# A change to a kernel

A Trainium2 kernel in raw Bass. Each change is traced through the code before it is run; then its result is given, and at the end why.

## The inputs

From the reference program:

~~~python
kernel_name = 'mk_flamingo_gated_d4_seqx_r8_5fb62d'
~~~

The reference program's inputs, by name, type and shape:

~~~text
x: float32 [4, 256, 256]
itok_BxS_13_99985: int32 [4, 256]
ctx_2048: float32 [4, 256, 256]
mask_Bx1xSxS_fk0: float32 [4, 1, 256, 256]
g_xattn: float32 [4]
g_ffn: float32 [4]
L0_ffn_gate_w: float32 [32, 256]
L0_ffn_Wg: float32 [32, 256, 96]
L0_ffn_Wu: float32 [32, 256, 96]
L0_ffn_Wd: float32 [32, 96, 256]
L0_ffn_cWg: float32 [16, 256, 128]
L0_ffn_cWu: float32 [16, 256, 128]
L0_ffn_cWd: float32 [16, 128, 256]
L1_xattn_Wq: float32 [256, 256]
L1_xattn_bq: float32 [256]
L1_xattn_Wkv: float32 [256, 512]
L1_xattn_bkv: float32 [512]
L1_xattn_Wp: float32 [256, 256]
L1_xattn_bp: float32 [256]
L1_ffn_gate_weight: float32 [128, 256]
L1_ffn_gate_up_proj: float32 [48, 192, 256]
L1_ffn_down_proj: float32 [48, 256, 96]
L1_ffn_old_to_new: int32 [128]
L2_xattn_Wq: float32 [256, 256]
L2_xattn_Wk: float32 [256, 256]
L2_xattn_Wv: float32 [256, 256]
L2_xattn_Wo: float32 [256, 256]
L2_xattn_gate: float32 [1, 32, 1, 1]
L2_ffn_gate_w: float32 [2, 256]
L2_ffn_w_gate: float32 [2, 1024, 256]
L2_ffn_w_up: float32 [2, 1024, 256]
L2_ffn_w_down: float32 [2, 256, 1024]
L3_ffn_w_gate: float32 [256, 8]
L3_ffn_w_gate_up: float32 [8, 256, 256]
L3_ffn_w_down: float32 [8, 128, 256]
L3_ffn_w_sh_gate_up: float32 [256, 1024]
L3_ffn_w_sh_down: float32 [512, 256]
~~~

## The kernel

This version passes the check below. Parts that the changes do not touch are left out, as marked.

~~~python
from contextlib import ExitStack
import numpy as np
import concourse.bass as bass
from concourse import mybir
F32 = mybir.dt.float32
F16 = mybir.dt.float16
I16 = mybir.dt.int16
I32 = mybir.dt.int32
ALU = mybir.AluOpType
ACT = mybir.ActivationFunctionType
AX = mybir.AxisListType
RMAX = bass.bass_isa.ReduceOp.max
P = 128
D = 256
KT = D // P
B, S = 4, 256
T = B * S
NT = T // P
HALF = 512
LAYERS = 8
# ... lines 21 to 25 left out
EXPERTS = {0: [2] * 4, 5: [8] * 2, 7: [1] * 8 + [4]}
# ... lines 27 to 30 left out
XT_ORDER = [0, 1, 2, 3, 4, 5, 7]
PRODUCTS = {0: 1, 1: 2, 3: 2, 5: 2, 7: 2}
ROUTER = {1: (0, 32, 4), 3: (32, 128, 8), 5: (160, 2, 1), 7: (162, 8, 2)}
# ... lines 34 to 38 left out
XS = 16.0
# ... lines 40 to 45 left out
CW = 1.0 / (CS * WS)
# ... lines 47 to 79 left out
def build(nc, w_blocks, w_router, w_attn, x_in, ctxt, tok_ids, mask, g_all, l2_bias_rows, l2_bias_v,
          l4_gate, o2n_col, o2n_row, k_sel, k_rope, k_ident, k_ident16, k_tri, k_iota, out):
    ctx = ExitStack()
    with ctx:
# ... lines 84 to 88 left out
        bank = [s2_all[:, i, :] for i in range(6)]
# ... lines 90 to 95 left out
        xt_hi = sb("xt_hi", [P, KT, T], F16)
        xt_lo = sb("xt_lo", [P, KT, T], F16)
# ... lines 98 to 122 left out
        moments = sb("moments", [P, NT, 2])
        std = sb("std", [P, NT])
        rstd = sb("rstd", [P, NT])
        eps = sb("eps", [P, 1])
# ... lines 127 to 133 left out
        small = sb("small", [P, 8, P])
# ... lines 135 to 226 left out
        ln_var = sem("ln_var")
        ln_std = sem("ln_std")
        ln_xn = sem("ln_xn")
        xt_ps = sem("xt_ps")
        xt_h = sem("xt_h")
        xt_l = sem("xt_l")
# ... lines 233 to 304 left out
        G = {}
# ... lines 306 to 315 left out
        def expert_of(l, blk):
            done = 0
            for e, n in enumerate(EXPERTS[l]):
# ... lines 319 to 321 left out
        def emptied(l, e, h):
            earlier = sum(len(EXPERTS[m]) for m in EXPERTS if m < l)
# ... lines 324 to 326 left out
        resident = [("c", k, slice(0, T)) for k in range(KT)] + \
                   [("aw", k, slice(h * (AWN // 2), (h + 1) * (AWN // 2))) for k in range(KT) for h in range(2)] + \
                   [("rw", k, slice(0, ROUTER_COLS)) for k in range(KT)]
# ... lines 330 to 335 left out
        def _(sp):
            def weight_block(n, j):
                sp.dma_start(w_in[:, j, :], w_blocks[n]).then_inc(w_land[j], 16)
            sp.dma_start(x[:, :, :], x_in).then_inc(s_x, 16)
            sp.dma_start(ident[:, :], k_ident).then_inc(s_first, 16)
            sp.dma_start(ident16[:, :], k_ident16).then_inc(s_first, 16)
            sp.dma_start(ids_i[:, :], tok_ids).then_inc(s_first, 16)
            sp.dma_start(g_raw[:, :], g_all.partition_broadcast(P)).then_inc(s_first, 16)
            for j in range(RING):
                weight_block(j, j)
            sp.dma_start(ctxf, ctxt).then_inc(s_const, 16)
            for k in range(4):
                c = slice(k * (AWN // 4), (k + 1) * (AWN // 4))
                sp.dma_start(awf[:, :, c], w_attn[:, :, c]).then_inc(s_const, 16)
            sp.dma_start(rwf, w_router).then_inc(s_const, 16)
            sp.dma_start(bias_rows[:, :, :].rearrange("p a d -> p (a d)"), l2_bias_rows.partition_broadcast(P)
                         ).then_inc(s_const, 16)
            sp.dma_start(bias_v[:, :], l2_bias_v).then_inc(s_const, 16)
            sp.dma_start(rope[:, :, :, :], k_rope).then_inc(s_const, 16)
            sp.dma_start(gate4[:, :], l4_gate.partition_broadcast(P)).then_inc(s_const, 16)
            def weight_blocks(it0, it1):
                with sp.Fori(it0, it1) as it:
                    for j in range(RING):
                        sp.wait_ge(w_split, it * RING + (j + 1 - RING))
                        sp.dma_start(w_in[:, j, :], w_blocks[bass.ds(it * RING + j, 1)].rearrange("a p n -> (a p) n")
                                     ).then_inc(w_land[j], 16)
            def turn_probabilities2():
                for n in range(L2_ALL):
                    sp.wait_ge(G[2, "exp"], n + 1)
                    if n >= P2T_BUFS:
                        sp.wait_ge(G[2, "pv"], n + 1 - P2T_BUFS)
                    sp.dma_start(p2_t[n % P2T_BUFS].rearrange("p (k q) -> p k q", k=NT), p2_f[n % P2_BUFS],
                                 transpose=True).then_inc(p2_turned[n % P2_BUFS], 16)
            def turn_heads4(g, kind):
# ... lines 370 to 372 left out
                sp.wait_ge(staged, g + 1)
                if g > 1:
                    sp.wait_ge(G[4, "s"], (g - 1) * L4_UNITS)
                if g > 1 and kind == 2:
                    sp.wait_ge(a4_as, (g - 1) * L4_UNITS)
                sp.dma_start(dst.rearrange("p (t q) -> p t q", t=NT), src.rearrange("p t h c -> p (t h c)"),
                             transpose=True).then_inc(done, 16)
            def turn_queries4(m):
                g, b = m // B, m % B
                sp.wait_ge(a4_amax, m + 1)
                if m > 1:
                    sp.wait_ge(a4_as, (m - 1) * HPG)
                sp.dma_start(q2_t[m % 2].rearrange("p (t q) -> p t q", t=2),
                             staging[0][g % 2][:, 2 * b:2 * b + 2, :, :].rearrange("p t h c -> p (t h c)"),
                             transpose=True).then_inc(a4_q2t[m % 2], 16)
            def turn_probabilities4():
                for kind in (2, 1, 0):
                    turn_heads4(0, kind)
                for n in range(L4_ALL):
                    g, u = n // L4_UNITS, n % L4_UNITS
                    sp.wait_ge(a4_lo, n + 1)
                    if n >= P4T_BUFS:
                        sp.wait_ge(G[4, "pv"], n + 1 - P4T_BUFS)
                    sp.dma_start(p4_t[n % P4T_BUFS].rearrange("p (k q) -> p k q", k=NT), p4_hl[n % HL_BUFS],
# ... lines 397 to 402 left out
            weight_blocks(1, attn2_it)
            turn_probabilities2()
# ... lines 405 to 411 stand in the diff
        def _(pool):
            n_own = [0]
            def split(blk, j, l):
# ... lines 415 to 419 left out
                nc.gpsimd.tensor_tensor(lo, w, hi, ALU.subtract).then_inc(w_split, 1)
# ... lines 421 to 438 left out
            def attention2():
# ... lines 440 to 442 left out
                def stage(g, s, peeled):
# ... lines 444 to 457 left out
                    nc.gpsimd.tensor_tensor(k_st[:, :, :, 16:32], kv, k_st[:, :, :, 0:16], ALU.subtract)
# ... lines 459 to 467 left out
            def attention4():
                def stage_keys(g, kind, part):
                    s, c = g % 2, slice(g * 32, g * 32 + 32)
# ... lines 471 to 477 left out
                    if part == 1:
                        n_pieces[0] += 2
                        pool.wait_ge(a4_piece, n_pieces[0])
                        nc.gpsimd.tensor_tensor(dst[:, :, :, 8:16], v, dst[:, :, :, 0:8], ALU.subtract).then_inc(done, 1)
                def stage_queries(g, part):
                    s, c = g % 2, slice(g * 32, g * 32 + 32)
# ... lines 484 to 492 left out
                    if part == 1:
                        n_pieces[0] += 2
                        pool.wait_ge(a4_piece, n_pieces[0])
                        nc.gpsimd.tensor_tensor(dst[:, :, :, 16:24], v, dst[:, :, :, 0:8], ALU.subtract).then_inc(a4_qst, 1)
                def stage_values(g, part):
                    s, c = g % 2, slice(g * 32, g * 32 + 32)
# ... lines 499 to 514 left out
                    if part == 2:
# ... lines 516 to 522 left out
                        nc.gpsimd.tensor_tensor(hl[1], st, hl[0], ALU.subtract).then_inc(a4_vst, 1)
                def low_part(n):
# ... lines 525 to 528 left out
                    nc.gpsimd.tensor_copy(hl[:, 0:HALF], p).then_inc(a4_hi, 1)
                    pool.wait_ge(a4_hi, n + 1)
                    nc.gpsimd.tensor_tensor(hl[:, HALF:2 * HALF], p, hl[:, 0:HALF], ALU.subtract).then_inc(a4_lo, 1)
                def adapter_maximum(m):
# ... lines 533 to 535 left out
                    src = small[:, 0, c:c + 8].rearrange("p (t h) -> p t h", t=2).unsqueeze(3)
# ... lines 537 to 544 left out
                    nc.gpsimd.tensor_tensor(dst[:, :, :, 25:26], amax_f.unsqueeze(3), dst[:, :, :, 24:25], ALU.subtract
# ... lines 546 to 587 left out
            for l in range(NLAYERS):
# ... lines 589 to 598 left out
        def _(pe):
            def mm3(outp, pairs, first=True, last=True):
                steps = [(a, c) for a, b, c, d in pairs] + [(a, d) for a, b, c, d in pairs] + \
                        [(b, c) for a, b, c, d in pairs]
                for n, (lhs, rhs) in enumerate(steps):
# ... lines 604 to 619 stand in the diff
                c0, ne, _ = ROUTER[l]
                for i in range(NT):
                    pairs = [(*x_tile(i)[k], rw_hi[:, k, c0:c0 + ne], rw_lo[:, k, c0:c0 + ne]) for k in range(KT)]
                    m = mm3(bank[(6 if l in EXPERTS else 4) + i // 4][:, (i % 4) * P:(i % 4) * P + ne], pairs)
                m.then_inc(s_logit, 1)
            def transpose_weights(l):
                f = SELECTED.index(l)
# ... lines 627 to 636 left out
            def map_experts():
                pe.wait_ge(m_oldc, 1)
                for i in range(NT):
                    t = slice(i * P, (i + 1) * P)
                    c = slice(i * KEPT, (i + 1) * KEPT)
# ... lines 642 to 646 left out
                for i in range(NT):
                    c = slice(i * KEPT, (i + 1) * KEPT)
# ... lines 649 to 652 left out
            def ffn(l):
                first, blocks = FFN[l]
                it0, it1 = first // RING, (first + blocks) // RING
                def gate_up(it, k, fresh):
                    s, h = k // 2, k % 2
                    if k % 2 == 0:
                        pe.wait_ge(w_split, it * RING + (k // 2 + 1))
                    if not fresh:
                        pe.wait_ge(s_hid, it * UNITS + (k - 1))
                    for a in range(PRODUCTS[l]):
                        pairs = [(w_hi[:, s, (2 * a + kk) * P:(2 * a + kk + 1) * P],
                                  w_lo[:, s, (2 * a + kk) * P:(2 * a + kk + 1) * P],
                                  xt_hi[:, kk, h * HALF:(h + 1) * HALF],
                                  xt_lo[:, kk, h * HALF:(h + 1) * HALF]) for kk in range(KT)]
                        m = mm3(bank[2 * h + a][:, :], pairs)
                    m.then_inc(s_gu, 1)
                def combine(it, k):
# ... lines 670 to 673 left out
                    nc.tensor.matmul(bank[2 * h + 2 - PRODUCTS[l]][:, :], w, cwt[:, h * HALF:(h + 1) * HALF],
# ... lines 675 to 684 left out
                gate_up(it0, 0, True)
                if l == 3:
                    turn_experts()
                    gate_up(it0, 1, True)
                    map_experts()
                transpose_weights(l)
                if l != 3:
                    gate_up(it0, 1, True)
                pe.wait_ge(s_sel, 16 * (SELECTED.index(l) + 1))
                pe.wait_ge(s_cwt, SELECTED.index(l) + 1)
# ... lines 695 to 697 left out
                def iteration(it, is_first, is_last):
                    for k in range(UNITS):
                        if k + 1 < UNITS:
                            if not (is_first and k == 0):
                                gate_up(it, k + 1, False)
                        elif not is_last:
                            gate_up(it + 1, 0, False)
# ... lines 705 to 715 left out
            def ffn_out(l):
                first, blocks = FFN[l]
                halves = 2 * blocks
                def gate_up(n):
                    blk, h = first + n // 2, n % 2
                    s = blk % RING
                    if h == 0:
                        pe.wait_ge(w_split, blk + 1)
                    if n > 1:
                        pe.wait_ge(s_hid, 2 * first + n - 1)
                    for a in range(PRODUCTS[l]):
                        pairs = [(w_hi[:, s, (2 * a + kk) * P:(2 * a + kk + 1) * P],
                                  w_lo[:, s, (2 * a + kk) * P:(2 * a + kk + 1) * P],
                                  xt_hi[:, kk, h * HALF:(h + 1) * HALF],
                                  xt_lo[:, kk, h * HALF:(h + 1) * HALF]) for kk in range(KT)]
                        m = mm3(bank[2 * h + a][:, :], pairs)
                    m.then_inc(s_gu, 1)
                def down(n):
# ... lines 734 to 739 left out
                    if n == 1 and l in ROUTER:
                        pe.wait_ge(s_lgr, {5: 1, 7: 2}[l])
                    for t in range(4):
                        i = 4 * h + t
                        pair = (hid_hi[:, h, t * P:(t + 1) * P], hid_lo[:, h, t * P:(t + 1) * P],
# ... lines 745 to 754 stand in the diff
                    down(n - 1)
                down(halves - 1)
            def c_tile(i):
                return [(c_hi[:, k, i * P:(i + 1) * P], c_lo[:, k, i * P:(i + 1) * P]) for k in range(KT)]
            def project(tile, bank0, name, done, copied=None):
                w0 = AW_COLS[name]
                for i in range(NT):
                    if copied is not None and i % 2 == 0:
                        pe.wait_ge(copied, i // 2 + 1)
                    pairs = [(*tile(i)[k], aw_hi[:, k, w0:w0 + D], aw_lo[:, k, w0:w0 + D]) for k in range(KT)]
# ... lines 765 to 777 left out
            def context2():
                project(c_tile, 0, "l2k", a2_k)
                w0 = AW_COLS["l2v"]
                for b in range(4):
                    c, h = b // 2, b % 2
                    pairs = [(aw_hi[:, k, w0 + c * P:w0 + (c + 1) * P], aw_lo[:, k, w0 + c * P:w0 + (c + 1) * P],
                              c_hi[:, k, h * HALF:(h + 1) * HALF], c_lo[:, k, h * HALF:(h + 1) * HALF])
                             for k in range(KT)]
# ... lines 786 to 793 left out
            def attention2():
                project(x_tile, 0, "l2q", a2_q)
                pe.wait_ge(a2_vi, 1)
                for i in range(NT):
                    for c in range(KT):
# ... lines 799 to 813 left out
                def scores(n):
# ... lines 815 to 818 left out
                    for h in range(2):
                        m = nc.tensor.matmul(bank[2 * (n % S2_BUFS) + h][:, :], turned[s][0][r:r + 32, i * P:(i + 1) * P],
                                             turned[s][1][r:r + 32, h * HALF:(h + 1) * HALF], start=True, stop=True)
# ... lines 822 to 850 left out
            def attention4():
# ... lines 852 to 871 left out
                def values(n):
# ... lines 873 to 880 left out
                    for h in range(2):
                        head = 2 * pair + h
                        v = slice(head * VC, (head + 1) * VC)
                        c = ((i % (NT // 2)) * HPG + head) * VC
                        pairs = []
                        for k in range(2):
                            w = (2 * h + k) * P
                            pairs.append((p4_t[n % P4T_BUFS][:, w:w + P], p4_t[n % P4T_BUFS][:, HALF + w:HALF + w + P],
# ... lines 889 to 905 left out
                def adapter_values(k):
                    m, head = k // HPG, k % HPG
                    s, b = m // B % 2, m % B
                    v = slice(head * VC, (head + 1) * VC)
# ... lines 910 to 913 left out
                    for qt in range(2):
# ... lines 915 to 923 left out
                        else:
                            hl = pa_hl[n_split(k) % AHL_BUFS]
                            pairs = []
                            for kt in range(2):
                                w = kt * S + qt * P
                                pairs.append((hl[:, w:w + P], hl[:, HALF + w:HALF + w + P],
# ... lines 930 to 946 left out
            def fp8_gemm():
                for h in range(2):
                    pe.wait_ge(f6_xq, h + 1)
                    for k in range(KT):
# ... lines 951 to 956 left out
                    for i in range(4 * h, 4 * h + 4):
                        b = i // 2
                        for k in range(KT):
                            m = nc.tensor.matmul(bank[i][:, k * D:(k + 1) * D], xt_hi[:, k, i * P:(i + 1) * P],
# ... lines 961 to 963 left out
            pe.wait_ge(s_first, 16 * FIRST_LOADS)
            pe.wait_ge(s_setup, 1)
# ... lines 966 to 972 stand in the diff
                if l == 1:
                    context2()
# ... lines 975 to 978 left out
                if l in EXPERTS:
# ... lines 980 to 983 left out
                    attention4()
                if l == 6:
# ... lines 986 to 999 stand in the diff
                ne = ROUTER[l][1]
                act.wait_ge(s_rexp_in, n + 1)
                nc.scalar.activation(expo[:, :, 0:ne], expo[:, :, 0:ne], ACT.Exp).then_inc(s_rexp, 1)
            def ffn(l):
                f = SELECTED.index(l)
# ... lines 1005 to 1029 left out
            def ffn_out(l):
# ... lines 1031 to 1045 left out
                if l == 5:
                    act.dma_start(ctx6.rearrange("p (k t) -> p k t", k=KT), ctxt).then_inc(f6_ctx, 16)
                for n in range(halves):
# ... lines 1049 to 1055 stand in the diff
                            act.wait_ge(s_const, 16 * LOADS)
                        src, hi, lo, scale = resident_part(n)
                        nc.scalar.activation(hi, src, ACT.Copy, scale=scale).then_inc(s_setup_act, 1)
            def output_projection(l):
                for b in range(4):
                    act.wait_ge(G[l, "ot"], b + 1)
                    k, c = b // 2, slice((b % 2) * HALF, (b % 2 + 1) * HALF)
                    nc.scalar.activation(xt_hi[:, k, c], bank[b][:, :], ACT.Identity,
                                         scale=small[:, 3, 64 + k:65 + k] if l == 2 else CS).then_inc(G[l, "oh"], 1)
# ... lines 1065 to 1069 left out
            def context2():
# ... lines 1071 to 1074 left out
                for b in range(4):
                    act.wait_ge(a2_v, b + 1)
                    c, h = b // 2, b % 2
                    nc.scalar.activation(vt[:, c, h * HALF:(h + 1) * HALF], bank[b][:, :], ACT.Identity,
                                         bias=bias_v[:, c:c + 1], scale=CW).then_inc(a2_vt, 1)
            def attention2():
# ... lines 1081 to 1090 left out
                for n in range(L2_ALL):
# ... lines 1092 to 1096 left out
                    nc.scalar.activation(p2[n % P2_BUFS], s2[n % S2_BUFS], ACT.Exp,
                                         bias=small[:, 1, s * L2_UNITS + v:s * L2_UNITS + v + 1],
                                         scale=scale_g[s][:, 0, i, h:h + 1],
                                         accum_out=small[:, 2, s * L2_UNITS + v:s * L2_UNITS + v + 1]
# ... lines 1101 to 1104 left out
            def attention4():
                act.wait_ge(ln_xn, 4 * NT + 1)
# ... lines 1107 to 1117 left out
                def adapter_exponential(k):
# ... lines 1119 to 1125 left out
                    else:
# ... lines 1127 to 1129 left out
                        nc.scalar.activation(pa_hl[j % AHL_BUFS][:, 0:HALF], bank[4 + k % 2][:, :], ACT.Exp, scale=1.0 / KS)
                        nc.scalar.activation(bank[4 + k % 2][:, :], bank[4 + k % 2][:, :], ACT.Exp, scale=1.0 / KS
                                             ).then_inc(a4_ahi, 1)
                def exp_bias(n):
                    c = n // L4_UNITS % 2 * 64 + 2 * (n % L4_UNITS)
                    act.wait_ge(G[4, "chain"], n + 1)
                    nc.scalar.activation(small[:, 1, c:c + 2], small[:, 0, c:c + 2], ACT.Identity, scale=-1.0,
                                         bias=ln_ps[:, :]).then_inc(G[4, "nb"], 1)
                exp_bias(0)
                for n in range(L4_ALL + ADAPTER_LAG):
                    if n < L4_ALL:
# ... lines 1141 to 1144 left out
                        for h in range(2):
                            c = g % 2 * 64 + 2 * u + h
                            m = nc.scalar.activation(p4[n % P4_BUFS][:, h, :], masked[:, n % 2, h, :], ACT.Exp,
                                                     bias=small[:, 1, c:c + 1], scale=1.0)
# ... lines 1149 to 1154 left out
            def fp8_gemm():
                act.wait_ge(ln_xn, 6 * NT + 1)
                for h in range(2):
                    act.wait_ge(f6_tp, h + 1)
                    for k in range(KT):
                        m = nc.scalar.activation(xt_hi[:, k, h * HALF:(h + 1) * HALF], bank16[4 + 2 * h + k][:, 0:HALF],
                                                 ACT.Copy)
                    m.then_inc(f6_tc, 1)
            def selector_load(l):
# ... lines 1164 to 1170 stand in the diff
                if l in SELECTED:
                    selector_load(l)
                if l == 3:
                    act.wait_ge(ln_xn, 3 * NT + 1)
                    act.dma_start(o2n_r, o2n_row.partition_broadcast(P)).then_inc(s_map, 16)
# ... lines 1176 to 1183 stand in the diff
                    router(l)
                if l == 1:
                    context2()
# ... lines 1187 to 1194 left out
                if l in EXPERTS:
# ... lines 1196 to 1203 left out
        def _(dve):
            n_own = [0]
            def link(ins):
                n_own[0] += 1
                ins.then_inc(s_v, 1)
                dve.wait_ge(s_v, n_own[0])
# ... lines 1210 to 1233 stand in the diff
                link(nc.vector.tensor_scalar(g_ffn[:, :], g_tanh[:, :], 1.0 / (HS * WS), None, ALU.mult))
                nc.vector.tensor_scalar(g_att[:, :], g_tanh[:, :], CW, None, ALU.mult)
                dve.wait_ge(s_first, 16 * FIRST_LOADS)
# ... lines 1237 to 1242 left out
                nc.vector.tensor_tensor(weights[:, :, 1], id_ge[:, 0, :], id_ge[:, 1, :], ALU.subtract)
                nc.vector.tensor_tensor(weights[:, :, 2], id_ge[:, 1, :], id_ge[:, 2, :], ALU.subtract)
                link(nc.vector.tensor_copy(weights[:, :, 3], id_ge[:, 2, :]))
            def router(l, part):
                n = list(ROUTER).index(l)
                _, ne, top = ROUTER[l]
                pad = max(ne, 8)
                b0 = 6 if l in EXPERTS else 4
                top8 = small[:, 0, 0:64].rearrange("p (t e) -> p t e", t=NT)
                total, inv = small[:, 1, 0:NT], small[:, 2, 0:NT]
# ... lines 1253 to 1263 left out
                if part == 1:
# ... lines 1265 to 1270 left out
                    if l in EXPERTS:
# ... lines 1272 to 1279 left out
                if part == 1:
# ... lines 1281 to 1283 left out
                    nc.vector.tensor_tensor(expo[:, :, 0:ne], logits[:, :, 0:ne],
                                            top8[:, :, 0:1].broadcast_to([P, NT, ne]), ALU.subtract
# ... lines 1286 to 1296 left out
                if part == 3:
# ... lines 1298 to 1303 left out
                    link(nc.vector.reciprocal(inv, total))
                    link(nc.vector.tensor_scalar(inv, inv, g_ffn[:, l:l + 1] if l in EXPERTS else GS, None, ALU.mult))
# ... lines 1306 to 1312 left out
            def map_experts():
                link(nc.vector.tensor_copy(old3[:, 0, :, :], expo[:, :, :]))
                nc.vector.tensor_tensor(old3[:, 1, :, :], expo[:, :, :], old3[:, 0, :, :], ALU.subtract)
                link(nc.vector.tensor_copy(old3[:, 2, :, :], replaced[:, :, 0:P]))
                nc.vector.memset(small[:, 7, 0:1], 0.0).then_inc(m_old, 1)
# ... lines 1318 to 1324 left out
            def ffn(l):
                f = SELECTED.index(l)
# ... lines 1327 to 1330 left out
                nc.vector.tensor_tensor(wsplit[:, :, 64:P], weights[:, :, :], wsplit[:, :, 0:64],
                                        ALU.subtract).then_inc(s_ws, 1)
                def unit(it, k, fresh):
# ... lines 1334 to 1343 left out
                    nc.vector.tensor_tensor(hid_lo[:, h, :], hid[:, h, :], hid_hi[:, h, :], ALU.subtract).then_inc(s_hl, 1)
# ... lines 1345 to 1351 left out
                for h in range(2):
                    dve.wait_ge(blk_done, 2 * (first + blocks) - 1 + h)
                    for b in (2 * h, 2 * h + 1):
                        xb = x[:, 2 * b:2 * b + 2, :].rearrange("p t d -> p (t d)")
# ... lines 1356 to 1363 stand in the diff
                def hidden(n):
                    h = n % 2
                    dve.wait_ge(s_silu, 2 * first + n + 1)
# ... lines 1367 to 1370 left out
                def hidden_low(n):
                    h = n % 2
                    dve.wait_ge(s_hh, 2 * first + n + 1)
                    nc.vector.tensor_tensor(hid_lo[:, h, :], hid[:, h, :], hid_hi[:, h, :], ALU.subtract).then_inc(s_hl, 1)
                def take(e, h):
                    blk = sum(EXPERTS[l][:e + 1])
# ... lines 1377 to 1390 left out
                def low_part(n):
                    src, hi, lo, scale = resident_part(n)
                    dve.wait_ge(s_setup_act, n + 2)
                    nc.vector.scalar_tensor_tensor(out=lo, in0=src, scalar=scale, in1=hi, op0=ALU.mult,
# ... lines 1395 to 1404 stand in the diff
                    if ends:
                        take(e, n % 2)
# ... lines 1407 to 1413 left out
                    if l == 5 and n < UNITS:
                        context6(n)
# ... lines 1416 to 1423 stand in the diff
                    dve.wait_ge(G[l, "oh"], b + 1)
                    nc.vector.scalar_tensor_tensor(out=xt_lo[:, k, c], in0=bank[b][:, :],
                                                   scalar=small[:, 3, 64 + k:65 + k] if l == 2 else CS,
                                                   in1=xt_hi[:, k, c], op0=ALU.mult, op1=ALU.subtract
# ... lines 1428 to 1434 left out
                for b in range(4):
                    dve.wait_ge(G[l, "y"], b + 1)
# ... lines 1437 to 1443 stand in the diff
                step, inv = small[:, 5, :], small[:, 6, :]
                wide = [P, NT * L2_HEADS, L2_DIM]
# ... lines 1446 to 1448 left out
                if k == 1:
                    link(nc.vector.tensor_scalar(sv, sv, 1.0 / 127.0, 1e-8, ALU.mult, ALU.max))
                    link(nc.vector.reciprocal(rv, sv))
                    nc.vector.tensor_scalar(svs, sv, CS * P2_SCALE, None, ALU.mult)
                    for c in range(KT):
                        m = nc.vector.tensor_scalar(vt[:, c, :], vt[:, c, :], rv[:, c:c + 1], MAGIC, ALU.mult, ALU.add)
                    link(m)
                if k == 2:
                    for c in range(KT):
# ... lines 1458 to 1465 left out
                if k == 5:
                    link(nc.vector.tensor_scalar(step, step, 1.0 / 127.0, 1e-8, ALU.mult, ALU.max))
                    link(nc.vector.reciprocal(inv, step))
# ... lines 1469 to 1473 left out
            def attention2():
                heads = kn.rearrange("p t (h d) -> p (t h) d", d=L2_DIM)
                step = small[:, 5, :].unsqueeze(2).broadcast_to([P, NT * L2_HEADS, L2_DIM])
# ... lines 1477 to 1488 left out
                step, inv = small[:, 4, :], small[:, 6, :]
                link(nc.vector.tensor_reduce(step, heads, AX.X, ALU.max, apply_absolute_value=True))
                link(nc.vector.tensor_scalar(step, step, 1.0 / 127.0, 1e-8, ALU.mult, ALU.max))
                link(nc.vector.reciprocal(inv, step))
# ... lines 1493 to 1497 left out
                nc.vector.tensor_scalar(small[:, 5, :], small[:, 4, :], -1.0, None, ALU.mult).then_inc(a2_ready, 1)
# ... lines 1499 to 1503 left out
                def maximum(g, s, v):
                    h, i, c = v // NT, v % NT, s * L2_UNITS + v
                    dve.wait_ge(G[2, "s"], g * L2_UNITS + (v + 1))
                    nc.vector.tensor_reduce(small[:, 0, c:c + 1], s2[(g * L2_UNITS + v) % S2_BUFS], AX.X, ALU.max
                                            ).then_inc(G[2, "chain"], 1)
                    dve.wait_ge(G[2, "chain"], g * L2_UNITS + (v + 1))
                    nc.vector.tensor_scalar(small[:, 1, c:c + 1], small[:, 0, c:c + 1], scale_g[s][:, 1, i, h:h + 1],
                                            float(np.log(255.0)), ALU.mult, ALU.add).then_inc(G[2, "nb"], 1)
                def normalise(g, s):
                    c = s * L2_UNITS
                    dve.wait_ge(G[2, "pv"], g * L2_UNITS + L2_UNITS)
                    nc.vector.reciprocal(small[:, 3, 0:L2_UNITS], small[:, 2, c:c + L2_UNITS]).then_inc(G[2, "sums"], 1)
                    dve.wait_ge(G[2, "sums"], g + 1)
                    inv = small[:, 3, 0:L2_UNITS].rearrange("p (h t) -> p t h", h=HPG)
# ... lines 1518 to 1528 left out
            def attention4():
                def rotate(y):
                    def tiles(buf, q):
                        return buf.rearrange("p (b q) (h d) -> p q b h d", q=2, d=L4_DIM)[:, q]
                    wide = [P, B, L4_HEADS, L4_DIM]
                    for q in range(2):
                        v, w = tiles(y, q), tiles(tmp, q)
# ... lines 1536 to 1559 left out
                nc.vector.memset(small[:, 7, 1:2], 0.0).then_inc(a4_ready, 1)
                dve.wait_ge(a4_e, 2)
                rotate(qn)
                nc.vector.memset(small[:, 7, 2:3], 0.0).then_inc(a4_ready, 1)
# ... lines 1564 to 1567 left out
                nc.vector.memset(small[:, 7, 0:1], 0.0).then_inc(a4_ready, 1)
                def maxima(n):
# ... lines 1570 to 1579 left out
                    for h in range(2):
                        m = nc.vector.tensor_tensor_reduce(out=masked[:, n % 2, h, :],
# ... lines 1582 to 1584 left out
                                                           accum_out=small[:, 0, c + h:c + h + 1])
                    m.then_inc(G[4, "chain"], 1)
                def normalise(g, half):
# ... lines 1588 to 1590 left out
                    tiles = NT // 2
                    o = bank[6 + half][:, 0:2 * tiles * HPG * VC].rearrange("p (t h c) -> p t h c", h=HPG, c=VC)
                    rs = small[:, 3, 32 * half:32 * half + 32].rearrange("p (t h) -> p t h", h=HPG)
# ... lines 1594 to 1596 left out
                    step(nc.vector.reciprocal(rs, o[:, :, :, L4_DIM]), 1)
                    step(nc.vector.tensor_tensor(t_o, o[:, :, :, 0:L4_DIM],
                                                 rs.unsqueeze(3).broadcast_to([P, 2 * tiles, HPG, L4_DIM]), ALU.mult), 2)
                    nc.vector.tensor_tensor(on[:, half * tiles:(half + 1) * tiles, bass.ds(g * 32, 32)]
                                            .rearrange("p t (h d) -> p t h d", h=HPG),
                                            t_o[:, 0:tiles], t_o[:, tiles:], ALU.add).then_inc(G[4, "free"], 1)
                def adapter_low(k):
                    if not whole(k):
# ... lines 1605 to 1607 left out
                        nc.vector.tensor_tensor(hl[:, HALF:2 * HALF], bank[4 + k % 2][:, :], hl[:, 0:HALF], ALU.subtract
# ... lines 1609 to 1624 left out
            def fp8(part, n0, n1, src, safe, dst):
                inv = small[:, 3, n0:n1]
                q, e = q6[:, n0 * P:n1 * P], e6[:, n0 * P:n1 * P]
                if part == 0:
                    link(nc.vector.reciprocal(inv, safe[:, n0:n1]))
# ... lines 1630 to 1637 left out
                if part == 3:
                    return nc.vector.tensor_tensor(dst[:, n0 * P:n1 * P], q, e, ALU.subtract)
# ... lines 1640 to 1650 left out
            def fp8_gemm():
                xmax, wall, prod = small[:, 2, 0:16], cmax[:, 1, :], small[:, 3, 64:96]
                xv = xn[:, :, :].rearrange("p t (k c) -> p (t k) c", c=P)
                for h in range(2):
                    n = slice(8 * h, 8 * h + 8)
                    dve.wait_ge(ln_xn, 6 * NT + 4 * h + 4)
# ... lines 1657 to 1663 left out
                for b in range(B):
                    ws_ = wall.rearrange("p (k b n) -> p b k n", k=KT, b=B)[:, b, :, :]
                    m = nc.vector.tensor_tensor(prod[:, 8 * b:8 * b + 8].rearrange("p (t k n) -> p t k n", t=2, k=KT),
                                                xmax[:, 4 * b:4 * b + 4].rearrange("p (t k) -> p t k", t=2)
                                                .unsqueeze(3).broadcast_to([P, 2, KT, 2]),
                                                ws_.unsqueeze(1).broadcast_to([P, 2, KT, 2]), ALU.mult)
                link(m)
                for h in range(2):
                    dve.wait_ge(f6_mm, h + 1)
                    for k in range(KT):
                        for i in range(4 * h, 4 * h + 4):
                            for n in range(2):
                                c = slice(n * P, (n + 1) * P)
                                m = nc.vector.scalar_tensor_tensor(out=x[:, i, c],
                                                                   in0=bank[i][:, k * D + n * P:k * D + (n + 1) * P],
# ... lines 1679 to 1685 stand in the diff
            nc.vector.memset(weights[:, :, :], 0.0)
# ... lines 1687 to 1697 stand in the diff
                    for part in (1, 2, 3):
                        router(l, part)
                if l == 3:
# ... lines 1701 to 1703 left out
                if l in EXPERTS:
                    ffn_out(l)
                if l == 2:
                    attention2()
                if l == 4:
# ... lines 1709 to 1715 stand in the diff
    sel = np.zeros((P, BLOCKS * P), np.float16)
    def put(l, rows):
        c = FFN[l][0] * P + np.arange(len(rows))
# ... lines 1719 to 1729 left out
def kernel(**inputs):
# ... lines 1731 to 1733 left out
    def by_k(w):
        return w.reshape(KT, P, -1).transpose(1, 0, 2)
    def blocks(gate, up, down):
        n = gate.shape[1] // P
        def cols(w):
            return w.reshape(KT, P, n, P).transpose(2, 1, 0, 3).reshape(n, P, D)
# ... lines 1740 to 1765 left out
    arrays = {
# ... lines 1767 to 1773 left out
        "g_all": np.stack([a["g_xattn"], a["g_ffn"]], axis=1).reshape(LAYERS),
# ... lines 1775 to 1797 left out
~~~

## The check

Each version is built for the chip and then run in the instruction-level simulator with its race detector on. The run must end, and the outputs must be finite and agree with the reference within bounds. A version can fail by a data race, a semaphore race, a deadlock, NaN or inf, wrong values, a read of memory that it has not written, or a refusal by the build. The simulator fills memory that was never written with NaN and refuses most reads of bytes that still belong to an earlier tile.

## Change 1, to the kernel above

~~~diff
--- before.py
+++ after.py
@@ -405,7 +405,7 @@
             weight_blocks(attn2_it, attn4_it)
             turn_probabilities4()
             weight_blocks(attn4_it, RUN_BLOCKS // RING)
-            sp.wait_ge(ln_var, LAYERS + 1)
+            sp.wait_ge(ln_var, 2 * LAYERS + 1)
             sp.dma_start(out, x[:, :, :]).then_inc(s_out, 16)
             sp.wait_ge(s_out, 16)
         @block.gpsimd
@@ -604,16 +604,20 @@
                     m = nc.tensor.matmul(outp, lhs, rhs, start=(first and n == 0),
                                          stop=(last and n == len(steps) - 1), skip_group_check=True)
                 return m
-            def transpose_xn(l):
+            def transpose_half(l, h):
                 n = XT_ORDER.index(l)
-                for b in range(4):
-                    k, h = b // 2, b % 2
-                    pe.wait_ge(ln_xn, l * NT + 4 * h + 4)
+                pe.wait_ge(ln_xn, l * NT + 4 * h + 4)
+                for k in range(KT):
                     for j in range(4):
-                        m = nc.tensor.transpose(bank[b][:, j * P:(j + 1) * P],
+                        m = nc.tensor.transpose(bank[2 * h + k][:, j * P:(j + 1) * P],
                                                 xn[:, 4 * h + j, k * P:(k + 1) * P], ident[:, :])
                     m.then_inc(xt_ps, 1)
-                pe.wait_ge(xt_l, 4 * n + 4)
+            def half_ready(l, h):
+                pe.wait_ge(xt_l, 4 * XT_ORDER.index(l) + 2 * h + 2)
+            def transpose_xn(l):
+                for h in range(2):
+                    transpose_half(l, h)
+                half_ready(l, 1)
             def x_tile(i):
                 return [(xt_hi[:, k, i * P:(i + 1) * P], xt_lo[:, k, i * P:(i + 1) * P]) for k in range(KT)]
             def router(l):
@@ -745,10 +749,14 @@
                                 w_hi[:, s, d0:d0 + D], w_lo[:, s, d0:d0 + D])
                         m = mm3(bank[4 + i // 2][:, (i % 2) * D:(i % 2 + 1) * D], [pair], first=fresh and i % 2 == 0, last=False)
                     m.then_inc(blk_done, 1)
+                transpose_half(l, 0)
+                half_ready(l, 0)
                 gate_up(0)
+                transpose_half(l, 1)
+                half_ready(l, 1)
+                gate_up(1)
                 if l in ROUTER:
                     router(l)
-                gate_up(1)
                 for n in range(1, halves):
                     if n + 1 < halves:
                         gate_up(n + 1)
@@ -966,7 +974,7 @@
             for l in range(NLAYERS):
                 if l == 1:
                     pe.wait_ge(s_setup, 1 + len(resident))
-                if l in XT_ORDER:
+                if l in XT_ORDER and l not in EXPERTS:
                     transpose_xn(l)
                 if l in SELECTED:
                     router(l)
@@ -986,14 +994,15 @@
                     fp8_gemm()
         @block.scalar
         def _(act):
-            def norm(l):
-                act.wait_ge(ln_var, l + 1)
-                nc.scalar.activation(std[:, :], moments[:, :, 1], ACT.Sqrt, bias=eps[:, :]).then_inc(ln_std, 1)
-            def transpose_xn(l):
+            def norm(l, h):
+                act.wait_ge(ln_var, 2 * l + h + 1)
+                nc.scalar.activation(std[:, 4 * h:4 * h + 4], moments[:, 4 * h:4 * h + 4, 1], ACT.Sqrt, bias=eps[:, :]
+                                     ).then_inc(ln_std, 1)
+            def transpose_half(l, h):
                 n = XT_ORDER.index(l)
-                for b in range(4):
-                    act.wait_ge(xt_ps, 4 * n + b + 1)
-                    nc.scalar.activation(xt_hi[:, b // 2, (b % 2) * HALF:(b % 2 + 1) * HALF], bank[b][:, :],
+                for k in range(KT):
+                    act.wait_ge(xt_ps, 4 * n + 2 * h + k + 1)
+                    nc.scalar.activation(xt_hi[:, k, h * HALF:(h + 1) * HALF], bank[2 * h + k][:, :],
                                          ACT.Copy, scale=XS).then_inc(xt_h, 1)
             def router(l):
                 n = list(ROUTER).index(l)
@@ -1049,7 +1058,7 @@
                     hidden(n)
                     if n + 1 < halves:
                         gate(n + 1)
-                    if n == 0 and l in ROUTER:
+                    if n == 1 and l in ROUTER:
                         router(l)
                     if l == 0 and n < UNITS:
                         if n == 0:
@@ -1164,7 +1173,12 @@
                 first, blocks = FFN[l]
                 act.dma_start(sel[:, 0:blocks * P], k_sel[:, first * P:(first + blocks) * P]).then_inc(s_sel, 16)
             for l in range(NLAYERS):
-                norm(l)
+                norm(l, 0)
+                if l in EXPERTS:
+                    transpose_half(l, 0)
+                norm(l, 1)
+                if l in EXPERTS:
+                    transpose_half(l, 1)
                 if l == 0:
                     act.wait_ge(s_first, 16 * FIRST_LOADS)
                     nc.scalar.activation(g_tanh[:, :], g_raw[:, :], ACT.Tanh).then_inc(s_setup_act, 1)
@@ -1176,8 +1190,9 @@
                     act.dma_start(o2n_c, o2n_col).then_inc(s_map, 16)
                     act.dma_start(iota, k_iota.partition_broadcast(P)).then_inc(s_map, 16)
                     act.dma_start(tri, k_tri).then_inc(s_map, 16)
-                if l in XT_ORDER:
-                    transpose_xn(l)
+                if l in XT_ORDER and l not in EXPERTS:
+                    for h in range(2):
+                        transpose_half(l, h)
                 if l == 3:
                     context4(0)
                 if l in SELECTED:
@@ -1210,24 +1225,24 @@
             def measure(l, i0, i1):
                 for i in range(i0, i1):
                     m = nc.vector.bn_stats(stats[:, i, :], x[:, i, :])
-                if i1 == NT:
-                    link(m)
-            def norm(l):
-                for i in range(NT):
+                link(m)
+            def norm(l, h):
+                tiles = range(4 * h, 4 * h + 4)
+                for i in tiles:
                     m = nc.vector.bn_aggr(moments[:, i, :], stats[:, i, :])
                 m.then_inc(ln_var, 1)
-                dve.wait_ge(ln_std, l + 1)
-                link(nc.vector.reciprocal(rstd[:, :], std[:, :]))
-                for i in range(NT):
+                dve.wait_ge(ln_std, 2 * l + h + 1)
+                link(nc.vector.reciprocal(rstd[:, 4 * h:4 * h + 4], std[:, 4 * h:4 * h + 4]))
+                for i in tiles:
                     nc.vector.tensor_scalar(xn[:, i, :], x[:, i, :], moments[:, i, 0:1], rstd[:, i:i + 1],
                                             ALU.subtract, ALU.mult).then_inc(ln_xn, 1)
-            def transpose_xn(l):
+            def transpose_half(l, h):
                 n = XT_ORDER.index(l)
-                for b in range(4):
-                    c = slice((b % 2) * HALF, (b % 2 + 1) * HALF)
-                    dve.wait_ge(xt_h, 4 * n + b + 1)
-                    nc.vector.scalar_tensor_tensor(out=xt_lo[:, b // 2, c], in0=bank[b][:, :], scalar=XS,
-                                                   in1=xt_hi[:, b // 2, c], op0=ALU.mult, op1=ALU.subtract
+                for k in range(KT):
+                    c = slice(h * HALF, (h + 1) * HALF)
+                    dve.wait_ge(xt_h, 4 * n + 2 * h + k + 1)
+                    nc.vector.scalar_tensor_tensor(out=xt_lo[:, k, c], in0=bank[2 * h + k][:, :], scalar=XS,
+                                                   in1=xt_hi[:, k, c], op0=ALU.mult, op1=ALU.subtract
                                                    ).then_inc(xt_l, 1)
             def id_router():
                 dve.wait_ge(s_setup_act, 1)
@@ -1356,8 +1371,10 @@
                         m = nc.vector.scalar_tensor_tensor(out=xb, in0=bank[4 + b][:, :], scalar=g_ffn[:, l:l + 1],
                                                            in1=xb, op0=ALU.mult, op1=ALU.add)
                     link(m)
-                    if l + 1 < LAYERS:
-                        measure(l + 1, 4 * h, 4 * h + 4)
+                    if h == 1 and l + 1 in XT_ORDER:
+                        transpose_half(l + 1, 0)
+                    measure(l + 1, 4 * h, 4 * h + 4)
+                    norm(l + 1, h)
             def ffn_out(l):
                 first, blocks = FFN[l]
                 halves, last_expert = 2 * blocks, len(EXPERTS[l]) - 1
@@ -1395,10 +1412,11 @@
                                                    op1=ALU.subtract).then_inc(s_setup, 1)
                 for n in range(halves):
                     hidden(n)
-                    if l in ROUTER and n == 0:
+                    if l in ROUTER and n == 1:
                         router(l, 1)
-                    if l in ROUTER and n in (1, 2):
-                        router(l, n + 1)
+                        router(l, 2)
+                    if l in ROUTER and n == 2:
+                        router(l, 3)
                     if l == 0 and n == 0:
                         id_router()
                     e, _, ends = expert_of(l, n // 2 - 1) if n > 1 else (0, False, False)
@@ -1416,8 +1434,11 @@
                 for h in range(2):
                     take(last_expert, h)
                     dve.wait_ge(s_acc, emptied(l, last_expert, h))
+                    if h == 1 and l + 1 in XT_ORDER:
+                        transpose_half(l + 1, 0)
                     if l + 1 < LAYERS:
                         measure(l + 1, 4 * h, 4 * h + 4)
+                        norm(l + 1, h)
             def output_projection(l):
                 for b in range(4):
                     k, c = b // 2, slice((b % 2) * HALF, (b % 2 + 1) * HALF)
@@ -1437,7 +1458,11 @@
                     xb = x[:, 2 * b:2 * b + 2, :].rearrange("p t d -> p (t d)")
                     link(nc.vector.scalar_tensor_tensor(out=xb, in0=bank[4 + b][:, :], scalar=g_att[:, l:l + 1],
                                                         in1=xb, op0=ALU.mult, op1=ALU.add))
+                    if b == 3:
+                        transpose_half(l + 1, 0)
                     measure(l + 1, 2 * b, 2 * b + 2)
+                    if b % 2:
+                        norm(l + 1, b // 2)
             def context2(k):
                 sv, rv, svs = small[:, 3, 0:2], small[:, 3, 2:4], small[:, 3, 64:66]
                 heads = kn.rearrange("p t (h d) -> p (t h) d", d=L2_DIM)
@@ -1679,7 +1704,10 @@
                                                                    scalar=prod[:, 4 * i + 2 * k + n:4 * i + 2 * k + n + 1],
                                                                    in1=x[:, i, c], op0=ALU.mult, op1=ALU.add)
                         link(m)
+                    if h == 1:
+                        transpose_half(7, 0)
                     measure(7, 4 * h, 4 * h + 4)
+                    norm(7, h)
             nc.vector.memset(zeros16[:, :], 0.0)
             nc.vector.memset(eps[:, :], EPS)
             nc.vector.memset(ln_ps[:, :], float(np.log(PS)))
@@ -1687,11 +1715,13 @@
             nc.vector.memset(small[:, :, :], 0.0).then_inc(s_setup, 1)
             dve.wait_ge(s_setup, 1)
             dve.wait_ge(s_x, 16)
-            measure(0, 0, NT)
+            for h in range(2):
+                measure(0, 4 * h, 4 * h + 4)
+                norm(0, h)
+            transpose_half(0, 0)
             for l in range(NLAYERS):
-                norm(l)
                 if l in XT_ORDER:
-                    transpose_xn(l)
+                    transpose_half(l, 1)
                 if l in ROUTER:
                     router(l, 0)
                 if l in SELECTED:
@@ -1709,7 +1739,7 @@
                     attention4()
                 if l == 6:
                     fp8_gemm()
-            nc.vector.memset(small[:, 7, 0:1], 0.0).then_inc(ln_var, LAYERS + 1 - NLAYERS)
+            nc.vector.memset(small[:, 7, 0:1], 0.0).then_inc(ln_var, 1)
 NLAYERS = 8
 RUN_BLOCKS = max(f + n for l, (f, n) in FFN.items() if l < NLAYERS)
 def selector():
~~~

### Trace

1. Hunks in order.
- SP: the final wait on `ln_var` goes from 9 to 17.
- PE: `transpose_xn` is split into `transpose_half(l, h)` (banks 2h, 2h+1; waits `ln_xn`, increments `xt_ps`) and `half_ready` (waits `xt_l`).
- PE `ffn_out`: half 0, gate_up(0), half 1, gate_up(1), then the router. The PE layer loop skips `transpose_xn` for layers in EXPERTS.
- ACT: `norm(l, h)` works on four columns of `std` and `moments` and waits for `ln_var` at 2l+h+1. `transpose_half` writes `xt_hi` and increments `xt_h`.
- ACT `ffn_out`: the router moves from n==0 to n==1.
- ACT layer loop: norm 0, half 0 if l is in EXPERTS, norm 1, half 1 if l is in EXPERTS. Other layers in `XT_ORDER` run both halves later.
- DVE: `measure` always links. `norm(l, h)` works on halves of `moments`, `rstd`, `xn`. `transpose_half` writes `xt_lo`.
- DVE tails of `ffn`, `ffn_out`, the y-accumulation and `fp8_gemm`: they now call `transpose_half(l+1, 0)` (in `ffn` and `ffn_out` only if l+1 is in `XT_ORDER`) before the second half's norm of layer l+1.
- DVE `ffn_out`: router parts 1 and 2 at n==1, part 3 at n==2.
- DVE start: measure and norm of both halves of layer 0, then `transpose_half(0, 0)`. The loop keeps only `transpose_half(l, 1)`.
- DVE end: the last memset increments `ln_var` by 1.

2. SP total. Each layer 0 to 7 gives two `ln_var` increments, 16 in all, and the memset gives the 17th. `2 * LAYERS + 1` is 17, so the constant matches. SP may issue the store only after all of DVE's program.

3. Start of layer 0. DVE runs measure(0,0,4), norm(0,0): `ln_var` = 1, waits `ln_std` 1. ACT norm(0,0) waits `ln_var` 1 and raises `ln_std` to 1. DVE takes the reciprocal, four `ln_xn` increments reach 4, then goes straight to measure(0,4,8) and norm(0,1): `ln_var` = 2.
Layer 0 is in EXPERTS, so ACT now runs transpose_half(0,0), waiting for `xt_ps` 1 and 2. PE, in `ffn_out(0)`, waits `ln_xn` 4, transposes into banks 0 and 1, and gives `xt_ps` 2. ACT gives `xt_h` 2, then norm(0,1) on `ln_var` 2 gives `ln_std` 2. DVE finishes norm(0,1), with `ln_xn` at 8, and runs transpose_half(0,0) on `xt_h` 1 and 2. No cycle here: DVE's first transpose half comes after both norms.

4. Does gate_up(0) overwrite bank 0 too early? PE's half_ready(0,0) waits `xt_l` 2. DVE's readings of banks 0 and 1 increment `xt_l`, and each of them waited for ACT's `xt_h`. Bank 0 is free of both readers.
Half 1 uses banks 2 and 3 with `xt_l` 4 before gate_up(1) writes bank 2. DVE's transpose_half(0,1) in the layer loop provides counts 3 and 4, after ACT's half 1 gives `xt_h` 3 and 4. Closed.

5. Tail of layer 0 on DVE, h=0. After `take` and the `s_acc` wait, `h == 1` is false; measure(1,0,4) ends with its link. Then norm(1,0): `ln_var` goes from 2 to 3, and DVE waits for `ln_std` at 2*1+0+1 = 3. ACT, having finished its layer 0, enters l=1 and runs norm(1,0): it waits `ln_var` 3, satisfied, and `ln_std` becomes 3. DVE writes `xn` tiles 0 to 3, `ln_xn` = 12. PE's earlier reads of those tiles were ordered before this through `xt_ps`, `xt_h` and DVE's own waits, so that overwrite is safe.

6. Tail of layer 0 on DVE, h=1. The lines are `if h == 1 and l + 1 in XT_ORDER: transpose_half(l + 1, 0)`, then `measure(l + 1, ...)` and `norm(l + 1, h)`. Layer 1 is in XT_ORDER at index 1, so DVE waits `xt_h` at 4*1 + 0 + 0 + 1 = 5. After layer 0 `xt_h` is 4. Who raises it to 5?

7. Only ACT's `transpose_half(1, 0)` would. ACT's loop for l=1 is `norm(l, 0)`; `if l in EXPERTS: transpose_half(l, 0)`; `norm(l, 1)`. EXPERTS has the keys 0, 5 and 7, so layer 1 skips the first transpose and goes on to norm(1,1). That waits `ln_var` at 2*1+1+1 = 4.
`ln_var` stands at 3. The fourth increment belongs to DVE's norm(1,1), which stands after the transpose_half(1,0) that DVE is blocked in. ACT's transposes for layer 1 stand further down, under `if l in XT_ORDER and l not in EXPERTS`.

8. Could another engine break the circle? PE reaches `transpose_xn(1)`, waits `ln_xn` 12, fills banks 0 and 1 and raises `xt_ps` to 6. It then waits `ln_xn` 16, also owed by DVE's norm(1,1). PE does not touch `xt_h` or `ln_var`. No printed line besides the transposes raises `xt_h`, and none besides the norms and DVE's closing memset raises `ln_var`. The passing code's counts (4n+b+1 for `xt_h`, l+1 for `ln_var`) left no room for extra increments in the left-out lines. The wait on each queue is in program order, so neither ACT nor DVE can pass its blocked wait.

9. Same shape elsewhere. Layer 1's DVE `ffn` tail calls transpose_half(2,0), layer 2's calls (3,0), layer 3's calls (4,0): all non-expert targets, all with the same circle. Targets 5 and 7 are experts, where ACT transposes half 0 before norm 1, so they would be sound. The fault is independent of timing.

10. Is anything met earlier? The operands of the halves are slices of tensors already used by the same engines, in fp32 and fp16 as before, so no build rule is newly strained. The router moves act only at layers 5 and 7, beyond the stop. Before the stop, PE's write to banks 0 and 1 for layer 1 waits on `ln_xn` 12, which DVE gives after its hidden work of layer 0 that waited on `s_silu`; no race is seen there. Left-out lines of `take` and of the hidden stage are not judged.

11. Weighing: the certain fault is the circle at the end of layer 0, with DVE waiting for `xt_h` 5, ACT for `ln_var` 4 and PE for `ln_xn` 16. It should occur on every schedule, ahead of any value reaching the output. The forecast is a deadlock.

Verdict before the run: it deadlocks (chance of passing: 3 in 100).

### Result

The version deadlocked.

~~~text
DeadlockException: Deadlock detected!
simulate(): machine quiescent with 55 timeline(s) still parked — deadlock:
  core 0 I-1205: parked on SemWait { wait: SyncWait { sync_type: semaphore, id: 124, ant_name: Some("blk_done"), wait_mode: sem_ge_reg, wait_value: None, wait_reg: Some("Pool_tmp_1202") }, receive_overhead_ns: 35 }
  core 0 I-12808: parked on SemWait { wait: SyncWait { sync_type: semaphore, id: 113, ant_name: Some("ln_var"), wait_mode: sem_ge_imm, wait_value: Some(4), wait_reg: None }, receive_overhead_ns: 8 }
  core 0 I-15448: parked on SemWait { wait: SyncWait { sync_type: semaphore, id: 117, ant_name: Some("xt_h"), wait_mode: sem_ge_imm, wait_value: Some(5), wait_reg: None }, receive_overhead_ns: 7 }
[cut]
~~~

## Trying a fix

Steps 6 to 8 found it: I-12808 parked on `ln_var` 4 is ACT's `norm(1, 1)`, and I-15448 parked on `xt_h` 5 is DVE's `transpose_half(1, 0)`. Of the 55 timelines the rest is cut. ACT must transpose half 0 before `norm(l, 1)` for every layer in `XT_ORDER`.

~~~diff
--- before.py
+++ after.py
@@ -1175,5 +1175,5 @@
             for l in range(NLAYERS):
                 norm(l, 0)
-                if l in EXPERTS:
+                if l in XT_ORDER:
                     transpose_half(l, 0)
                 norm(l, 1)
@@ -1192,6 +1192,5 @@
                     act.dma_start(tri, k_tri).then_inc(s_map, 16)
                 if l in XT_ORDER and l not in EXPERTS:
-                    for h in range(2):
-                        transpose_half(l, h)
+                    transpose_half(l, 1)
                 if l == 3:
                     context4(0)
~~~

PE's half 0 needs only `ln_xn` 12, so `xt_ps` 6 and `xt_h` 6 now precede `ln_var` 4; targets 2, 3 and 4 follow the same order and each half is still counted once. The new risk is PE refilling banks 0 and 1 while DVE finishes the second half of a tail, which reads banks 6 and 7. Waits on `ln_xn`, whose meaning became weaker, and the untested router moves remain the main doubt. Chance of passing: 80 in 100.

The patched version passed the check.

The check confirms that the circle is gone for targets 1, 2, 3 and 4; the patched version was not run on a chip. The patch cures the fault and keeps the change's early half 0. For layers 1 and 3 ACT still does half 1 after the layer's loads. The cause's "for every layer in `XT_ORDER`" is too wide: at layer 0 DVE runs both norms before `transpose_half(0, 0)`. The forecast's doubt about the waits on `ln_xn` was a guess.

## Why change 1 failed

The deciding rule comes from the code: each engine's stream blocks at a wait whose only increment lies beyond another engine's blocked wait. Before the change, ACT and DVE both ran the whole `norm(l)` ahead of every transpose of that layer, so their orders agreed. A chip would hang too (not run); the Trainium skill's page on debugging hangs names an unsatisfiable set of semaphore waits as a cause.

The trace in hindsight. Steps 6 and 7 decided it. Step 8 added PE's wait for `ln_xn` 16, which agrees with `l * NT + 4 * h + 4` = 8+4+4 but is not in the printed part of the message. The result agrees with step 8's inference, made from the old wait counts, that the left-out lines hold no extra increment that would break the circle. Step 10 left `take` and the hidden stage unjudged; the run got past them in layer 0. Step 9's repeats at targets 2, 3 and 4 were not reached in the failing run; the patched version removes them through the same guard. It also ran the router moves at layers 5 and 7, which lay beyond the stop.

To carry over. When a stage is split into halves and interleaved with another on several engines, write out each engine's order for every class of layer, since a guard such as `l in EXPERTS` on one engine and `l + 1 in XT_ORDER` on another can give opposite orders and a circular wait.
